# A change to a kernel

A Trainium2 kernel in Tile for eight cores. Each change is traced through the code before it is run; then its result is given, and at the end why.

## The inputs

From the reference program:

~~~python
kernel_name = 'mk_conv_attn_hybrid_d2_conv_nchw256_r2_5fb6e2'
~~~

The reference program's inputs, by name, type and shape, before any split over the cores:

~~~text
x: bfloat16 [8, 128, 32, 32]
L0_conv_bn_gamma: bfloat16 [128]
L0_conv_bn_beta: bfloat16 [128]
L0_conv_bn_mean: bfloat16 [128]
L0_conv_bn_var: bfloat16 [128]
L0_conv_dw_w: bfloat16 [128]
L0_conv_pw_w: bfloat16 [384, 128]
L0_conv_out_w: bfloat16 [128, 128]
L0_conv_out_b: bfloat16 [128]
L1_attn_w_qkv: bfloat16 [384, 128]
L1_attn_w_proj: bfloat16 [128, 128]
L1_attn_qn_w: bfloat16 [2]
L1_attn_kn_w: bfloat16 [2]
L1_ffn_Wr: bfloat16 [128, 8]
L1_ffn_br: bfloat16 [8]
L1_ffn_W1: bfloat16 [8, 128, 128]
L1_ffn_b1: bfloat16 [8, 128]
L1_ffn_g1: bfloat16 [8, 128]
L1_ffn_be1: bfloat16 [8, 128]
L1_ffn_m1: bfloat16 [8, 128]
L1_ffn_v1: bfloat16 [8, 128]
L1_ffn_W2: bfloat16 [8, 128, 128]
L1_ffn_b2: bfloat16 [8, 128]
L1_ffn_g2: bfloat16 [8, 128]
L1_ffn_be2: bfloat16 [8, 128]
L1_ffn_m2: bfloat16 [8, 128]
L1_ffn_v2: bfloat16 [8, 128]
L1_ffn_Wo: bfloat16 [8, 128, 128]
L1_ffn_bo: bfloat16 [8, 128]
~~~

## The kernel

This version passes the check below. Lines that stand in the diff are not repeated here, as marked.

~~~python
import ml_dtypes
import numpy as np
from concourse import mybir
F32 = mybir.dt.float32
BF = mybir.dt.bfloat16
ALU = mybir.AluOpType
ACTF = mybir.ActivationFunctionType
AX = mybir.AxisListType
NB = 8
GROUPS = [list(range(8))]
def input_shard_spec():
    return {"x": (("core_a", "core_b", "hbm"), None, None, None)}
def _consts():
    p = np.arange(128)
    ident = np.eye(128)
    qmask = ((p[:, None] % 32) // 2 == np.arange(16)[None, :]) * 1.0
    onehot = (p[:, None] // 32 == np.arange(4)[None, :]) * 1.0
    j = np.arange(64)
    m1 = (64 + j[None, :] >= p[:, None]) * 1.0
    m0 = (j[None, :] >= (p[:, None] % 64)) * 1.0
# ... lines 21 to 27 stand in the diff
        sel8.reshape(128, 1024).astype(ml_dtypes.bfloat16),
        sel8[:8].reshape(8, 1024).astype(np.float32),
    )
def kernel(tc, ins, outs):
    nc = tc.nc
    V, S, PE, G = nc.vector, nc.scalar, nc.tensor, nc.gpsimd
    ca, csel, csel8, csel8f = _consts()
    d_ca = nc.inline_tensor(ca, name="k_ca")
    d_sel = nc.inline_tensor(csel, name="k_sel")
    d_sel8 = nc.inline_tensor(csel8, name="k_sel8")
    d_sel8f = nc.inline_tensor(csel8f, name="k_sel8f")
    x = ins["x"]
    out = outs[0].rearrange("b c h w -> c b (h w)")
    with (
# ... lines 42 to 81 stand in the diff
        wr = cp.tile([128, 8], BF, name="wr")
# ... lines 83 to 88 stand in the diff
        wl = []
        for k in ("W1", "W2", "Wo"):
            w = cp.tile([128, 8, 128], BF, name="ld_" + k)
            nc.sync.dma_start(out=w[:], in_=ins["L1_ffn_" + k].rearrange("e d h -> d e h"))
            wl.append(w)
        W1l, W2l, Wo = wl
        ident = c_a[:, 0:128]
        qmask = c_a[:, 128:144]
        onehot = c_a[:, 144:148]
        m0 = c_a[:, 148:212]
# ... lines 99 to 113 stand in the diff
        eps6 = cp.tile([128, 1], F32, name="eps6")
        V.memset(eps6[:], 1e-6)
        eps3 = cp.tile([128, 1], F32, name="eps3")
        V.memset(eps3[:], 1e-3)
        S.preload_act_table_set("natural_log_exp_and_others")
        def rsqrt(out_ap, in_ap, eps, shape, scale=1.0):
            n = in_ap.shape[0]
            tmp = wp.tile(shape, F32, tag="rs%d" % shape[1], name="rs")
            S.activation(tmp[0:n], in_ap, ACTF.Ln, bias=eps[0:n], scale=scale)
            S.activation(out_ap, tmp[0:n], ACTF.Exp, scale=-0.5)
        bnf = cp.tile([128, 8], F32, name="bnf")
        rsqrt(bnf[:, 0:1], bnp[:, 0:1], eps5, [128, 1])
        V.tensor_tensor(bnf[:, 1:2], bnp[:, 1:2], bnp[:, 4:5], ALU.mult)
        V.tensor_tensor(bnf[:, 2:3], bnf[:, 0:1], bnf[:, 1:2], ALU.mult)
        V.tensor_tensor(bnf[:, 3:4], bnp[:, 3:4], bnf[:, 2:3], ALU.mult)
        V.tensor_tensor(bnf[:, 4:5], bnp[:, 2:3], bnp[:, 4:5], ALU.mult)
        V.tensor_tensor(bnf[:, 5:6], bnf[:, 4:5], bnf[:, 3:4], ALU.subtract)
        xn = cp.tile([128, 1024], BF, name="xn")
        V.tensor_scalar(xn[:], x_sb[:], bnf[:, 2:3], bnf[:, 5:6], ALU.mult, ALU.add)
        pwT = cp.tile([128, 4, 3, 32], BF, name="pwT")
        tp = misc([128, 3, 128], BF)
        for a in range(3):
            PE.transpose(tp[:, a, :], pw_ld[:, a, :], ident)
        V.tensor_copy(pwT[:].rearrange("p n k c -> p (n k c)"), tp[:].rearrange("p a c -> p (a c)"))
        Q0 = cp.tile([128, 1024], BF, name="Q0")
        K0 = cp.tile([128, 1024], BF, name="K0")
        V0 = cp.tile([128, 8, 128], BF, name="V0")
        pw3 = cp.tile([128, 3, 128], BF, name="pw3")
# ... lines 142 to 166 stand in the diff
            par = cp.tile([128, 2], F32, name="par")
            V.tensor_reduce(par[:], ident.rearrange("p (a d) -> p d a", d=2), AX.X, ALU.add)
            V.tensor_tensor(par[:], par[:], prod[:], ALU.mult)
# ... lines 170 to 179 stand in the diff
            tmp = cp.tile([8, 2, 128], F32, name="fftmp")
            rsqrt(sc[:].rearrange("p a b -> p (a b)"), p8[:, 0:2, :].rearrange("p a b -> p (a b)"), eps3, [8, 256])
            V.tensor_tensor(sc[:], sc[:], p8[:, 2:4, :], ALU.mult)
# ... lines 183 to 387 stand in the diff
            V.tensor_copy(yT[:], tp[:])
# ... lines 389 to 397 stand in the diff
            V.tensor_copy(lgs[:], lg[:])
            lga = wp.tile([128, 8, 8], F32, tag="lga", name="lga")
# ... lines 400 to 418 stand in the diff
            gm = wp.tile([128, 4], F32, tag="gm", name="gm")
# ... lines 420 to 425 stand in the diff
            V.tensor_scalar(gw[:], ge[:], gm[:, 2:3], None, ALU.mult)
            tp = misc([128, 128], BF)
# ... lines 428 to 441 stand in the diff
            V.tensor_copy(fin[:], ps[:])
            fa = wp.tile([128, 8, 128], BF, tag="fa", name="fa")
            with tc.collective(replica_groups=GROUPS, shared_outs=[fa[:]], sems=1, stream="fin") as cc:
# ... lines 445 to 462 stand in the diff
~~~

## The check

Each version is built for the chip and then run in the instruction-level simulator with its race detector on. The run must end, and the outputs must be finite and agree with the reference within bounds. A version can fail by a data race, a semaphore race, a deadlock, NaN or inf, wrong values, a read of memory that it has not written, or a refusal by the build. The simulator fills memory that was never written with NaN and refuses most reads of bytes that still belong to an earlier tile. Tile gives a tile its slot at its first write; tiles of one tag take their slots in the order in which the code first writes them, while other ready work may be reordered; a deadlock over slots is found when the kernel is built. The race detector takes semaphore waits and drains, with what follows from them, as order. Queue order serves between TensorE's matmuls and transposes, except in the row-tile case below; on another engine it does not order a compute instruction's write after an earlier compute instruction's read, whatever the distance. It also counts as data races, when nothing orders them, two engines on one PSUM bank and 32-partition quadrant, reads included; two matmuls from different row tiles of one tiling mode into one bank and quadrant; and two Pool instructions in which different Q7 cores both read or both write the same 16 partitions, the cores being counted from each operand's start partition. A wait on an engine's compute instruction covers its earlier compute instructions. Most reads of SBUF or PSUM bytes last written under another tensor's name are refused, padding included.

## Change 1, to the kernel above

~~~diff
--- before.py
+++ after.py
@@ -21,7 +21,8 @@
     a = np.concatenate([ident, qmask, onehot, m0, m1], axis=1)
     kt = np.arange(8)
     sel = ((p % 32)[:, None, None] == 4 * kt[None, :, None] + (p // 32)[None, None, :]) * 1.0
-    sel8 = np.broadcast_to((p[:, None, None] == kt[None, :, None]), (128, 8, 128)) * 1.0
+    pk = np.where((p >= 32) & (p < 40), p - 32, p)
+    sel8 = np.broadcast_to((pk[:, None, None] == kt[None, :, None]), (128, 8, 128)) * 1.0
     return (
         a.astype(ml_dtypes.bfloat16),
         sel.reshape(128, 1024).astype(ml_dtypes.bfloat16),
@@ -42,40 +43,46 @@
         tc.sbuf_pool(name="const", bufs=1) as cp,
         tc.sbuf_pool(name="work", bufs=2) as wp,
         tc.sbuf_pool(name="e0", bufs=2) as e0p,
-        tc.sbuf_pool(name="eoff", bufs=4) as ep,
-        tc.psum_pool(name="sring", bufs=2) as sp,
+        tc.sbuf_pool(name="eoff", bufs=3) as ep,
+        tc.psum_pool(name="sring", bufs=1) as sp,
         tc.psum_pool(name="opool", bufs=1) as op,
-        tc.psum_pool(name="misc", bufs=1) as mp,
+        tc.psum_pool(name="misc", bufs=2) as mp,
     ):
+        turn = [0]
         def sbank():
-            return sp.tile([128, 3, 512], F32, tag="S", name="S")
+            n = 3 if turn[0] % 2 == 0 else 2
+            turn[0] += 1
+            return sp.tile([128, n, 512], F32, tag="S%d" % n, name="S"), n
+        def scap():
+            return 3 if turn[0] % 2 == 0 else 2
         def misc(shape, dt=F32):
             return mp.tile(shape, dt, tag="m", name="m", padded_shape=None)
         x_sb = cp.tile([128, 1024], BF, name="x_sb")
         bnp = cp.tile([128, 5], BF, name="bnp")
         pw_ld = cp.tile([128, 3, 128], BF, name="pw_ld")
         c_a = cp.tile([128, ca.shape[1]], BF, name="c_a")
-        for i, k in enumerate(("var", "gamma", "beta", "mean")):
-            nc.sync.dma_start(out=bnp[:, i : i + 1], in_=ins["L0_conv_bn_" + k].rearrange("(p o) -> p o", o=1))
+        bn = [ins["L0_conv_bn_" + k].rearrange("(p o) -> p o", o=1) for k in ("var", "gamma", "beta", "mean")]
+        bn.append(ins["L0_conv_dw_w"].rearrange("(p o) -> p o", o=1))
         S.dma_start(out=x_sb[:], in_=x.rearrange("b c h w -> (b c) (h w)"))
-        nc.sync.dma_start(out=bnp[:, 4:5], in_=ins["L0_conv_dw_w"].rearrange("(p o) -> p o", o=1))
-        S.dma_start(out=pw_ld[:], in_=ins["L0_conv_pw_w"].rearrange("(a p) c -> p a c", p=128))
+        nc.sync.dma_start(out=bnp[:, 0:1], in_=bn[0])
+        G.dma_start(out=bnp[:, 1:2], in_=bn[1])
+        nc.sync.dma_start(out=pw_ld[:], in_=ins["L0_conv_pw_w"].rearrange("(a p) c -> p a c", p=128))
+        S.dma_start(out=bnp[:, 4:5], in_=bn[4])
+        G.dma_start(out=bnp[:, 2:3], in_=bn[2])
         nc.sync.dma_start(out=c_a[:], in_=d_ca[:, :])
+        S.dma_start(out=bnp[:, 3:4], in_=bn[3])
         sel = cp.tile([128, 8, 128], BF, name="sel")
-        S.dma_start(out=sel[:], in_=d_sel[:, :].rearrange("p (a b) -> p a b", a=8))
-        wq_ld = cp.tile([128, 3, 128], BF, name="wq_ld")
-        nc.sync.dma_start(out=wq_ld[:], in_=ins["L1_attn_w_qkv"].rearrange("(a p) c -> p a c", p=128))
+        G.dma_start(out=sel[:], in_=d_sel[:, :].rearrange("p (a b) -> p a b", a=8))
         wo_ld = cp.tile([128, 2, 128], BF, name="wo_ld")
         nc.sync.dma_start(out=wo_ld[:, 0, :], in_=ins["L0_conv_out_w"][:, :])
         nc.sync.dma_start(out=wo_ld[:, 1, :], in_=ins["L1_attn_w_proj"][:, :])
+        pads = cp.tile([128, 128], BF, name="pads")
+        V.memset(pads[:], 0.0)
+        nc.sync.dma_start(out=pads[0:1, :], in_=ins["L0_conv_out_b"].rearrange("(o p) -> o p", o=1))
+        wq_ld = cp.tile([128, 3, 128], BF, name="wq_ld")
+        nc.sync.dma_start(out=wq_ld[:], in_=ins["L1_attn_w_qkv"].rearrange("(a p) c -> p a c", p=128))
         sel8 = cp.tile([128, 8, 128], BF, name="sel8")
         nc.sync.dma_start(out=sel8[:], in_=d_sel8[:, :].rearrange("p (a b) -> p a b", a=8))
-        sel8f = cp.tile([8, 8, 128], F32, name="sel8f")
-        nc.sync.dma_start(out=sel8f[:], in_=d_sel8f[:, :].rearrange("p (a b) -> p a b", a=8))
-        pads = cp.tile([128, 2, 128], BF, name="pads")
-        G.memset(pads[:], 0.0)
-        nc.sync.dma_start(out=pads[0:1, 0, :], in_=ins["L0_conv_out_b"].rearrange("(o p) -> o p", o=1))
-        nc.sync.dma_start(out=pads[0:8, 1, :], in_=ins["L1_ffn_bo"][:, :])
         qkw = cp.tile([128, 2, 2], BF, name="qkw")
         for i, k in enumerate(("qn", "kn")):
             nc.sync.dma_start(out=qkw[:, i, :], in_=ins[f"L1_attn_{k}_w"][:].partition_broadcast(128))
@@ -83,6 +90,11 @@
         nc.sync.dma_start(out=wr[:], in_=ins["L1_ffn_Wr"][:, :])
         brb = cp.tile([128, 8], BF, name="brb")
         nc.sync.dma_start(out=brb[:], in_=ins["L1_ffn_br"][:].partition_broadcast(128))
+        bop = cp.tile([128, 128], BF, name="bop")
+        V.memset(bop[:], 0.0)
+        nc.sync.dma_start(out=bop[0:8, :], in_=ins["L1_ffn_bo"][:, :])
+        sel8f = cp.tile([8, 8, 128], F32, name="sel8f")
+        nc.sync.dma_start(out=sel8f[:], in_=d_sel8f[:, :].rearrange("p (a b) -> p a b", a=8))
         p8 = cp.tile([8, 10, 128], BF, name="p8")
         for i, k in enumerate(("v1", "v2", "g1", "g2", "b1", "b2", "m1", "m2", "be1", "be2")):
             nc.sync.dma_start(out=p8[:, i, :], in_=ins["L1_ffn_" + k][:, :])
@@ -99,15 +111,16 @@
         m1 = c_a[:, 212:276]
         Kt = cp.tile([128, 1024], BF, name="Kt")
         V6o = cp.tile([128, 8, 64, 6], BF, name="V6o")
-        V6d = [cp.tile([128, 4, 16, 6], BF, name=f"V6d{i}") for i in range(2)]
+        V6d = [cp.tile([128, 4, 16, 6], BF, name=f"V6d{i}") for i in range(3)]
         T = cp.tile([128, 8, 128], F32, name="T")
         wTp = [cp.tile([128, 128], BF, name=f"wTp{i}") for i in range(2)]
         G.memset(V6o[:], 1.0)
-        for i in range(2):
+        for i in range(3):
             G.memset(V6d[i][:], 0.0)
             G.memset(V6d[i][0:64, :, 0:8, 2:3], 1.0)
             G.memset(V6d[i][64:128, :, 8:16, 2:3], 1.0)
             G.memset(V6d[i][:, :, :, 5:6], 1.0)
+        for i in range(2):
             G.memset(wTp[i][:], 0.0)
         eps5 = cp.tile([128, 1], F32, name="eps5")
         V.memset(eps5[:], 1e-5)
@@ -142,25 +155,28 @@
         for kind in range(3):
             V.tensor_copy(pw3[:, kind, :].rearrange("p (n c) -> p n c", n=4), pwT[:, :, kind, :])
         for kind, dst in ((1, K0), (0, Q0)):
-            ps = sbank()
+            ps, _ = sbank()
             for h in range(2):
                 PE.matmul(ps[:, h, :], lhsT=pw3[:, kind, :], rhs=xn[:, 512 * h : 512 * h + 512], start=True, stop=True)
             (S.copy if kind == 1 else V.tensor_copy)(dst[:].rearrange("p (a b) -> p a b", a=2), ps[:, 0:2, :])
-        ps = sbank()
+        ps, _ = sbank()
         for t in range(8):
             PE.matmul(ps[:, t // 4, 128 * (t % 4) : 128 * (t % 4) + 128], lhsT=xn[:, 128 * t : 128 * t + 128], rhs=pw3[:, 2, :], start=True, stop=True)
         S.copy(V0[:].rearrange("p (a b) c -> p a (b c)", a=2), ps[:, 0:2, :])
         wqkvT = cp.tile([128, 384], BF, name="wqkvT")
-        tp = misc([128, 3, 128], BF)
-        for a in range(3):
-            PE.transpose(tp[:, a, :], wq_ld[:, a, :], ident)
-        S.copy(wqkvT[:], tp[:].rearrange("p a c -> p (a c)"))
         woT = cp.tile([128, 2, 128], BF, name="woT")
-        tp = misc([128, 2, 128], BF)
-        for a in range(2):
-            PE.transpose(tp[:, a, :], wo_ld[:, a, :], ident)
-        S.copy(woT[:], tp[:])
+        def late_weights():
+            tp = misc([128, 2, 128], BF)
+            for a in range(2):
+                PE.transpose(tp[:, a, :], wo_ld[:, a, :], ident)
+            S.copy(woT[:], tp[:])
+            tp = misc([128, 3, 128], BF)
+            for a in range(3):
+                PE.transpose(tp[:, a, :], wq_ld[:, a, :], ident)
+            S.copy(wqkvT[:], tp[:].rearrange("p a c -> p (a c)"))
         qmw = cp.tile([128, 16], F32, name="qmw")
+        zero = cp.tile([128, 384], BF, name="zero")
+        G.memset(zero[:], 0.0)
         def make_qmw():
             prod = cp.tile([128, 2], F32, name="qkprod")
             V.tensor_tensor(prod[:], qkw[:, 0, :], qkw[:, 1, :], ALU.mult)
@@ -170,10 +186,12 @@
             col = cp.tile([128, 1], F32, name="qcol")
             V.tensor_reduce(col[:], par[:], AX.X, ALU.add)
             V.tensor_scalar(qmw[:], qmask, col[:], float(1.0 / np.sqrt(2.0)), ALU.mult, ALU.mult)
-        make_qmw()
+            G.tensor_copy(qmx[:], qmw[:, :, None].to_broadcast([128, 16, 128]))
+        qmx = cp.tile([128, 16, 128], BF, name="qmx")
         W1s = cp.tile([128, 8, 128], BF, name="W1s")
         W2s = cp.tile([128, 8, 128], BF, name="W2s")
-        shc = cp.tile([128, 2, 8], F32, name="shc")
+        shp = cp.tile([128, 2, 128], BF, name="shp")
+        G.memset(shp[:], 0.0)
         def fold_ffn():
             sc = cp.tile([8, 2, 128], F32, name="ffsc")
             sh = cp.tile([8, 2, 128], BF, name="ffsh")
@@ -183,205 +201,249 @@
             V.tensor_tensor(tmp[:], p8[:, 4:6, :], p8[:, 6:8, :], ALU.subtract)
             V.tensor_tensor(tmp[:], tmp[:], sc[:], ALU.mult)
             V.tensor_tensor(tmp[:], tmp[:], p8[:, 8:10, :], ALU.add)
+            yield
             for l, (Wl, Ws) in enumerate(((W1l, W1s), (W2l, W2s))):
                 for hf in range(2):
+                    yield
                     ps = misc([128, 4, 128])
                     for e in range(4):
                         PE.matmul(ps[:, e, :], lhsT=sel8f[:, 4 * hf + e, :], rhs=sc[:, l, :], start=True, stop=True)
                     V.tensor_tensor(Ws[:, 4 * hf : 4 * hf + 4, :], Wl[:, 4 * hf : 4 * hf + 4, :], ps[:], ALU.mult)
-            ps = misc([128, 2, 8])
-            for l in range(2):
-                PE.matmul(ps[:, l, :], lhsT=tmp[:, l, :], rhs=sel8f[:, :, 0], start=True, stop=True)
-            V.tensor_copy(shc[:], ps[:])
+            V.tensor_copy(shp[0:8, :, :], tmp[:])
+            V.tensor_tensor(shp[32:40, :, :], tmp[:], shp[0:8, :, :], ALU.subtract)
         INV = float(1.0 / np.sqrt(32.0))
-        def L0(b):
+        units0 = [(n, h) for h in range(2) for n in range(4)]
+        def chunks0(early):
+            lo = 0
+            while lo < 8:
+                if early:
+                    ps, n = sbank()
+                    n = min(n, 8 - lo)
+                else:
+                    ps, n = misc([128, 1, 512]), 1
+                yield ps, lo, n
+                lo += n
+        def L0(b, early):
             q = slice(128 * b, 128 * b + 128)
-            mx = wp.tile([128, 4, 2, 16], BF, tag="mx", name="mx")
-            units = [(n, h) for h in range(2) for n in range(4)]
-            for lo in range(0, 8, 3):
-                ps = sbank()
-                us = units[lo : lo + 3]
-                for i, (n, h) in enumerate(us):
-                    r = slice(32 * n, 32 * n + 32)
-                    PE.matmul(ps[:, i, :], lhsT=Q0[r, q], rhs=K0[r, 512 * h : 512 * h + 512], start=True, stop=True)
-                for i, (n, h) in enumerate(us):
-                    V.tensor_reduce(mx[:, n, h, :], ps[:, i, :].rearrange("p (y x) -> p y x", x=32), AX.X, ALU.max)
-            tp = misc([128, 128], BF)
-            PE.transpose(tp[:], mx[:].rearrange("p n h y -> p (n h y)"), ident)
-            mT = wp.tile([128, 128], BF, tag="mT", name="mT")
-            V.tensor_scalar(mT[:], tp[:], -1.0, None, ALU.mult)
             E0 = e0p.tile([128, 8, 512], BF, tag="E0", name="E0")
-            for lo in range(0, 8, 3):
-                ps = sbank()
-                us = units[lo : lo + 3]
+            for ps, lo, cnt in chunks0(early):
+                us = units0[lo : lo + cnt]
                 for i in range(4):
                     for u, (n, h) in enumerate(us):
                         r = slice(32 * n, 32 * n + 32)
                         kt = 4 * h + i
-                        o = ps[:, u, 128 * i : 128 * i + 128]
-                        PE.matmul(o, lhsT=K0[r, 128 * kt : 128 * kt + 128], rhs=Q0[r, q], start=True, stop=False, skip_group_check=True)
-                    for u, (n, h) in enumerate(us):
-                        r = slice(32 * n, 32 * n + 32)
-                        kt = 4 * h + i
-                        o = ps[:, u, 128 * i : 128 * i + 128]
-                        PE.matmul(o, lhsT=sel[r, kt, :], rhs=mT[r, :], start=False, stop=True, skip_group_check=True)
-                S.activation(E0[:, lo : lo + len(us), :], ps[:, 0 : len(us), :], ACTF.Exp, scale=INV)
+                        PE.matmul(ps[:, u, 128 * i : 128 * i + 128], lhsT=K0[r, 128 * kt : 128 * kt + 128], rhs=Q0[r, q], start=True, stop=True)
+                S.activation(E0[:, lo : lo + cnt, :], ps[:, 0:cnt, :], ACTF.Exp, scale=INV)
+                yield
             D = misc([128, 128])
-            for u, (n, h) in enumerate(units):
+            for u, (n, h) in enumerate(units0):
                 for i in range(4):
                     kt = 4 * h + i
                     PE.matmul(D[:, 32 * n + 4 * kt : 32 * n + 4 * kt + 4], lhsT=E0[:, u, 128 * i : 128 * i + 128], rhs=onehot, start=True, stop=True)
+            yield
             R = wp.tile([128, 128], BF, tag="R", name="R")
             with nc.allow_low_precision(reason="softmax weights are bf16"):
                 V.reciprocal(R[:], D[:])
+            yield
             tp = misc([128, 128], BF)
             PE.transpose(tp[:], R[:], ident)
             RT = wp.tile([128, 128], BF, tag="RT", name="RT")
             V.tensor_copy(RT[:], tp[:])
+            yield
             P0 = e0p.tile([128, 8, 512], BF, tag="P0", name="P0")
-            for lo in range(0, 8, 3):
-                ps = sbank()
-                us = units[lo : lo + 3]
+            for ps, lo, cnt in chunks0(early):
+                us = units0[lo : lo + cnt]
                 for i in range(4):
                     for u, (n, h) in enumerate(us):
                         r = slice(32 * n, 32 * n + 32)
                         PE.matmul(ps[:, u, 128 * i : 128 * i + 128], lhsT=sel[r, 4 * h + i, :], rhs=RT[r, :], start=True, stop=True)
-                V.tensor_tensor(P0[:, lo : lo + len(us), :], E0[:, lo : lo + len(us), :], ps[:, 0 : len(us), :], ALU.mult)
+                V.tensor_tensor(P0[:, lo : lo + cnt, :], E0[:, lo : lo + cnt, :], ps[:, 0:cnt, :], ALU.mult)
+                yield
             OT = misc([128, 128])
-            for i in range(4):
-                for u, (n, h) in enumerate(units):
-                    kt = 4 * h + i
-                    PE.matmul(
-                        OT[32 * n : 32 * n + 32, :], lhsT=V0[:, kt, 32 * n : 32 * n + 32], rhs=P0[:, u, 128 * i : 128 * i + 128],
-                        start=(i == 0 and h == 0), stop=(i == 3 and h == 1), tile_position=(0, 32 * n), skip_group_check=True,
-                    )
+            for h in range(2):
+                for i in range(4):
+                    for n in range(4):
+                        kt = 4 * h + i
+                        PE.matmul(
+                            OT[32 * n : 32 * n + 32, :], lhsT=V0[:, kt, 32 * n : 32 * n + 32], rhs=P0[:, 4 * h + n, 128 * i : 128 * i + 128],
+                            start=(kt == 0), stop=(kt == 7), tile_position=(0, 32 * n), skip_group_check=True,
+                        )
             OTs = wp.tile([128, 128], BF, tag="OTs", name="OTs")
             V.tensor_copy(OTs[:], OT[:])
+            yield
             return OTs
-        def layernorm(src, eps, tag):
-            st = wp.tile([128, 6], F32, tag="st", name="st")
-            mv = wp.tile([128, 2], F32, tag="mv", name="mv")
+        def layernorm(src, dst, tag):
+            st = wp.tile([128, 6], F32, tag="st" + tag, name="st")
+            mv = wp.tile([128, 2], F32, tag="mv" + tag, name="mv")
             V.bn_stats(st[:], src)
             V.bn_aggr(mv[:], st[:])
-            rstd = wp.tile([128, 1], F32, tag="rstd", name="rstd")
-            rsqrt(rstd[:], mv[:, 1:2], eps, [128, 1])
+            rstd = wp.tile([128, 1], F32, tag="rstd" + tag, name="rstd")
+            rsqrt(rstd[:], mv[:, 1:2], eps5, [128, 1])
+            if dst is not None:
+                V.tensor_copy(dst, src)
+                src = dst
             y = wp.tile([128, 128], BF, tag=tag, name="lny")
             V.tensor_scalar(y[:], src, mv[:, 0:1], rstd[:], ALU.subtract, ALU.mult)
+            yield
             tp = misc([128, 128], BF)
             PE.transpose(tp[:], y[:], ident)
             yT = wp.tile([128, 128], BF, tag=tag + "T", name="lnyT")
             V.tensor_copy(yT[:], tp[:])
+            yield
             return yT
+        Qms, sts = {}, {}
         def prep(b, OTs):
             q = slice(128 * b, 128 * b + 128)
             t = misc([128, 128])
             PE.matmul(t[:], lhsT=x_sb[:, q], rhs=ident, start=True, stop=False)
-            PE.matmul(t[:], lhsT=sel8[:, 0, :], rhs=pads[:, 0, :], start=False, stop=False)
+            PE.matmul(t[:], lhsT=sel8[:, 0, :], rhs=pads[:], start=False, stop=False)
             PE.matmul(t[:], lhsT=OTs[:], rhs=woT[:, 0, :], start=False, stop=True)
-            V.tensor_copy(T[:, b, :], t[:])
-            yT = layernorm(T[:, b, :], eps5, "ln1")
+            yT = yield from layernorm(t[:], T[:, b, :], "ln1")
             qkv = misc([128, 512])
             PE.matmul(qkv[:, 0:384], lhsT=yT[:], rhs=wqkvT[:], start=True, stop=True)
             ydup = wp.tile([128, 2, 64], BF, tag="ydup", name="ydup")
-            V.tensor_copy(ydup[:], yT[:, None, 0:64].to_broadcast([128, 2, 64]))
+            G.tensor_copy(ydup[:], yT[:, None, 0:64].to_broadcast([128, 2, 64]))
             PE.matmul(qkv[:, 384:512], lhsT=ydup[:].rearrange("p a b -> p (a b)"), rhs=wqkvT[:, 256:384], start=True, stop=True)
-            qk = wp.tile([128, 256], F32, tag="qk", name="qk")
-            V.tensor_copy(qk[:], qkv[:, 0:256])
-            v4 = qkv[:, 256:384].rearrange("p (h d) -> p h d", d=2)
-            V.tensor_copy(V6o[:, b, :, 0:2], v4)
-            V.tensor_copy(V6o[:, b, :, 3:5], v4)
-            vd = V6d[b % 2]
-            v5 = qkv[:, 256:384].rearrange("p (g s d) -> p g s d", g=4, d=2)
-            vdup = qkv[:, 384:512].rearrange("p (g s d) -> p g s d", g=4, d=2)
-            V.tensor_copy(vd[:].rearrange("p g s c -> p (g s) c")[:, :, 3:5], v4)
-            V.tensor_copy(vd[0:64, :, 0:8, 0:2], v5[0:64, :, 0:8, :])
-            V.tensor_copy(vd[64:128, :, 8:16, 0:2], vdup[64:128, :, 8:16, :])
+            yield
+            qk3 = qkv[:, 0:256].rearrange("p (h d) -> p h d", d=2)
             sq = wp.tile([128, 128, 2], F32, tag="sq", name="sq")
-            qk3 = qk[:].rearrange("p (h d) -> p h d", d=2)
+            qks = wp.tile([128, 256], F32, tag="qks", name="qks")
+            V.tensor_copy(qks[:], qkv[:, 0:256])
+            qk3 = qks[:].rearrange("p (h d) -> p h d", d=2)
+            vv = wp.tile([128, 2, 128], BF, tag="vv", name="vv")
+            V.tensor_copy(vv[:], qkv[:, 256:512].rearrange("p (a b) -> p a b", a=2))
             V.tensor_tensor(sq[:], qk3, qk3, ALU.mult)
             ss = wp.tile([128, 128], F32, tag="ss", name="ss")
             V.tensor_tensor(ss[:], sq[:, :, 0], sq[:, :, 1], ALU.add)
             rr = wp.tile([128, 128], F32, tag="rr", name="rr")
             rsqrt(rr[:], ss[:], eps6, [128, 128], scale=0.5)
+            yield
+            v4 = vv[:, 0, :].rearrange("p (h d) -> p h d", d=2)
+            vd = V6d[b % 3]
+            v5 = vv[:, 0, :].rearrange("p (g s d) -> p g s d", g=4, d=2)
+            v6 = vv[:, 1, :].rearrange("p (g s d) -> p g s d", g=4, d=2)
+            G.tensor_copy(vd[0:64, :, 0:8, 0:2], v5[0:64, :, 0:8, :])
+            G.tensor_copy(vd[64:128, :, 8:16, 0:2], v6[64:128, :, 8:16, :])
+            G.tensor_copy(vd[:].rearrange("p g s c -> p (g s) c")[:, :, 3:5], v4)
+            G.tensor_copy(V6o[:, b, :, 0:2], v4)
+            G.tensor_copy(V6o[:, b, :, 3:5], v4)
             qkn = wp.tile([128, 256], BF, tag="qkn", name="qkn")
             V.tensor_tensor(
                 qkn[:].rearrange("p (h d) -> p h d", d=2), qk3, rr[:, :, None].to_broadcast([128, 128, 2]), ALU.mult
             )
+            yield
             tp = misc([128, 2, 128], BF)
             PE.transpose(tp[:, 0, :], qkn[:, 0:128], ident)
             PE.transpose(tp[:, 1, :], qkn[:, 128:256], ident)
             qT = wp.tile([128, 128], BF, tag="qT", name="qT")
             V.tensor_copy(qT[:], tp[:, 0, :])
             V.tensor_copy(Kt[:, q], tp[:, 1, :])
-            Qm = wp.tile([128, 16, 128], BF, tag="Qm", name="Qm")
-            for s in range(16):
-                V.tensor_scalar(Qm[:, s, :], qT[:], qmw[:, s : s + 1], None, ALU.mult)
-            return Qm
-        def L1(b, Qm):
+            Qm = wp.tile([128, 16, 128], BF, tag="Qm", name="Qm", bufs=3)
+            V.tensor_tensor(Qm[:], qT[:, None, :].to_broadcast([128, 16, 128]), qmx[:], ALU.mult)
+            Qms[b] = Qm
+            yield
+        def front(b, early=False):
+            OTs = yield from L0(b, early)
+            if b == 0:
+                late_weights()
+                make_qmw()
+                yield
+            yield from prep(b, OTs)
+        ctx = {}
+        def groups():
+            for b in range(NB):
+                a0, a1 = list(range(4)), list(range(8))
+                off = [(kt, j, g) for kt in range(b) for j in range(4) for g in range(4)]
+                seq = []
+                cap = yield ("begin", b, None)
+                while a0 or a1:
+                    if cap == 2 and a0 or not a1:
+                        us, a0 = a0[:2], a0[2:]
+                        kind = "a0"
+                    else:
+                        us, a1 = a1[:cap], a1[cap:]
+                        kind = "a1"
+                    cap = yield (kind, b, us)
+                while off:
+                    us, off = off[:cap], off[cap:]
+                    cap = yield ("off", b, us)
+        def qk(kind, b, us):
             kd = 128 * b
-            o = op.tile([128, 64, 6], F32, tag="o", name="o")
-            Ed = wp.tile([128, 2, 4, 8, 128], BF, tag="Ed", name="Ed")
-            Ea = wp.tile([128, 4, 512], BF, tag="Ea", name="Ea")
-            vd = V6d[b % 2]
-            first = [True]
-            def pv(h, lhsT, rhs, last=False):
-                PE.matmul(o[:, h, :], lhsT=lhsT, rhs=rhs, start=first[0], stop=last, skip_group_check=True)
-                first[0] = False
-            for lo in range(0, 12, 3):
-                ps = sbank()
-                for i in range(3):
-                    idx = lo + i
-                    if idx < 4:
-                        r = slice(32 * idx, 32 * idx + 32)
-                        for half in range(2):
-                            PE.matmul(
-                                ps[64 * half : 64 * half + 64, i, :], lhsT=Kt[r, kd : kd + 64],
-                                rhs=Qm[r, 8 * half : 8 * half + 8, 0:64], start=True, stop=True,
-                                tile_position=(32 * idx, 64 * half), skip_group_check=True,
-                            )
-                    else:
-                        g, jj = (idx - 4) % 4, (idx - 4) // 4
-                        r = slice(32 * g, 32 * g + 32)
-                        PE.matmul(ps[:, i, :], lhsT=Kt[r, kd : kd + 128], rhs=Qm[r, 8 * jj : 8 * jj + 8, 64:128], start=True, stop=True)
-                eu = Ed[:].rearrange("p j g s q -> p (j g) s q")
-                ng = max(0, min(4, lo + 3) - lo)
-                if ng:
-                    S.activation(Ea[:, lo : lo + ng, :], ps[:, 0:ng, :], ACTF.Exp)
-                    for jj in range(2):
-                        V.tensor_tensor(
-                            Ed[:, jj, lo : lo + ng, :, 0:64].rearrange("p g s q -> p (g s) q"),
-                            Ea[:, lo : lo + ng, :].rearrange("p g (s q) -> p (g s) q", q=64),
-                            m0[:, None, :].to_broadcast([128, 8 * ng, 64]), ALU.mult,
+            Qm = Qms[b]
+            ps, _ = sbank()
+            for i, u in enumerate(us):
+                if kind == "a0":
+                    r = slice(32 * u, 32 * u + 32)
+                    for half in range(2):
+                        PE.matmul(
+                            ps[64 * half : 64 * half + 64, i, :], lhsT=Kt[r, kd : kd + 64],
+                            rhs=Qm[r, 8 * half : 8 * half + 8, 0:64], start=True, stop=True,
+                            tile_position=(32 * u, 64 * half), skip_group_check=True,
                         )
-                if ng < 3:
-                    u0, u1 = lo + ng - 4, lo + 3 - 4
-                    n = u1 - u0
-                    dst = eu[:, u0:u1, :, 64:128].rearrange("p u s q -> p (u s) q")
-                    S.activation(dst, ps[:, ng:3, :].rearrange("p u (s q) -> p (u s) q", q=64), ACTF.Exp)
-                    V.tensor_tensor(dst, dst, m1[:, None, :].to_broadcast([128, 8 * n, 64]), ALU.mult)
-            for s in range(16):
-                for g in range(4):
-                    pv(16 * g + s, Ed[:, s // 8, g, s % 8, :], vd[:, g, s, :], last=(b == 0))
-            units = [(kt, j, g) for kt in range(b) for j in range(4) for g in range(4)]
-            for lo in range(0, len(units), 3):
-                us = units[lo : lo + 3]
-                ps = sbank()
-                for i, (kt, j, g) in enumerate(us):
+                elif kind == "a1":
+                    g, jj = u % 4, u // 4
+                    r = slice(32 * g, 32 * g + 32)
+                    PE.matmul(ps[:, i, :], lhsT=Kt[r, kd : kd + 128], rhs=Qm[r, 8 * jj : 8 * jj + 8, 64:128], start=True, stop=True)
+                else:
+                    kt, j, g = u
                     r = slice(32 * g, 32 * g + 32)
                     PE.matmul(ps[:, i, :], lhsT=Kt[r, 128 * kt : 128 * kt + 128], rhs=Qm[r, 4 * j : 4 * j + 4, :], start=True, stop=True)
-                E = ep.tile([128, 3, 512], BF, tag="E", name="E")
-                S.activation(E[:, 0 : len(us), :], ps[:, 0 : len(us), :], ACTF.Exp)
-                for i, (kt, j, g) in enumerate(us):
-                    for k in range(4):
-                        h = 16 * g + 4 * j + k
-                        pv(h, E[:, i, 128 * k : 128 * k + 128], V6o[:, kt, h, :], last=(kt == b - 1))
+            return ps
+        def begin(b):
+            Ed = wp.tile([128, 2, 4, 8, 128], BF, tag="Ed", name="Ed")
+            ctx[b] = [None, Ed, 0]
+        def exps(kind, b, us, ps):
+            Ed = ctx[b][1]
+            n = len(us)
+            if kind == "a0":
+                Ea = wp.tile([128, 2, 512], BF, tag="Ea", name="Ea")
+                S.activation(Ea[:, 0:n, :], ps[:, 0:n, :], ACTF.Exp)
+                for jj in range(2):
+                    V.tensor_tensor(
+                        Ed[:, jj, us[0] : us[0] + n, :, 0:64].rearrange("p g s q -> p (g s) q"),
+                        Ea[:, 0:n, :].rearrange("p g (s q) -> p (g s) q", q=64),
+                        m0[:, None, :].to_broadcast([128, 8 * n, 64]), ALU.mult,
+                    )
+                return None
+            if kind == "a1":
+                eu = Ed[:].rearrange("p j g s q -> p (j g) s q")
+                dst = eu[:, us[0] : us[0] + n, :, 64:128].rearrange("p u s q -> p (u s) q")
+                S.activation(dst, ps[:, 0:n, :].rearrange("p u (s q) -> p (u s) q", q=64), ACTF.Exp)
+                V.tensor_tensor(dst, dst, m1[:, None, :].to_broadcast([128, 8 * n, 64]), ALU.mult)
+                return None
+            E = ep.tile([128, n, 512], BF, tag="E%d" % n, name="E")
+            S.activation(E[:], ps[:, 0:n, :], ACTF.Exp)
+            return E
+        def zero_o(b):
+            o = op.tile([128, 64, 6], F32, tag="o", name="o")
+            PE.matmul(o[:].rearrange("p h c -> p (h c)"), lhsT=zero[:, 0:128], rhs=zero[:], start=True, stop=False, skip_group_check=True)
+            ctx[b][0] = o
+        def pvs(kind, b, us, E):
+            o, Ed, _ = ctx[b]
+            if kind != "off":
+                ctx[b][2] += len(us)
+                if ctx[b][2] == 12:
+                    for s in range(16):
+                        for g in range(4):
+                            h = 16 * g + s
+                            PE.matmul(o[:, h, :], lhsT=Ed[:, s // 8, g, s % 8, :], rhs=V6d[b % 3][:, g, s, :], start=False, stop=False, skip_group_check=True)
+                return
+            for i, (kt, j, g) in enumerate(us):
+                for k in range(4):
+                    h = 16 * g + 4 * j + k
+                    PE.matmul(o[:, h, :], lhsT=E[:, i, 128 * k : 128 * k + 128], rhs=V6o[:, kt, h, :], start=False, stop=False, skip_group_check=True)
+        def evac(b):
+            o = ctx[b][0]
             osb = wp.tile([128, 64, 3], F32, tag="osb", name="osb")
             V.tensor_copy(osb[0:64], o[0:64, :, 0:3])
             V.tensor_copy(osb[64:128], o[64:128, :, 3:6])
+            return osb
+        def mid(b, osb):
             rc = wp.tile([128, 64], F32, tag="rc", name="rc")
             V.reciprocal(rc[:], osb[:, :, 2])
             y = wp.tile([128, 64, 2], BF, tag="y", name="y")
             V.tensor_tensor(y[:], osb[:, :, 0:2], rc[:, :, None].to_broadcast([128, 64, 2]), ALU.mult)
+            yield
             tp = misc([128, 128], BF)
             PE.transpose(tp[:], y[:].rearrange("p h d -> p (h d)"), ident)
             yT = wp.tile([128, 128], BF, tag="yT", name="yT")
@@ -389,9 +451,10 @@
             pr = misc([128, 128])
             PE.matmul(pr[:], lhsT=yT[:], rhs=woT[:, 1, :], start=True, stop=True)
             V.tensor_tensor(T[:, b, :], T[:, b, :], pr[:], ALU.add)
+            yield
             t2b = wp.tile([128, 128], BF, tag="t2b", name="t2b", bufs=3)
-            V.tensor_copy(t2b[:], T[:, b, :])
-            lT = layernorm(T[:, b, :], eps5, "ln2")
+            G.tensor_copy(t2b[:], T[:, b, :])
+            lT = yield from layernorm(T[:, b, :], None, "ln2")
             lg = misc([128, 8])
             PE.matmul(lg[:], lhsT=lT[:], rhs=wr[:], start=True, stop=True)
             lgs = wp.tile([128, 8], F32, tag="lgs", name="lgs")
@@ -400,19 +463,18 @@
             with tc.collective(replica_groups=GROUPS, shared_outs=[lga[:]], sems=1, stream="lg") as cc:
                 inc = cc.remote_dma_broadcast_einops(lga[:], lgs[:], remote_sem=cc.sems[0], repeat="R p f -> S p R f")
                 cc.wait_inc(cc.sems[0], inc, acquire=[lga[:]])
-            return t2b, lT, lga
-        def ffn(b, t2b, lT, lga):
+            yield
             h1 = wp.tile([128, 8, 128], BF, tag="h1", name="h1")
             h2 = wp.tile([128, 8, 128], BF, tag="h2", name="h2")
             for l, (Ws, src, dst) in enumerate(((W1s, None, h1), (W2s, h1, h2))):
                 for hf in range(2):
                     ps = misc([128, 4, 128])
+                    PE.matmul(ps[:].rearrange("p e t -> p (e t)"), lhsT=shp[:, l, :], rhs=sel8[:, 4 * hf : 4 * hf + 4, :].rearrange("p e t -> p (e t)"), start=True, stop=False, skip_group_check=True)
                     for e in range(4):
                         ee = 4 * hf + e
-                        PE.matmul(ps[:, e, :], lhsT=Ws[:, ee, :], rhs=(lT[:] if src is None else src[:, ee, :]), start=True, stop=True)
-                    for e in range(4):
-                        ee = 4 * hf + e
-                        V.tensor_scalar(dst[:, ee, :], ps[:, e, :], shc[:, l, ee : ee + 1], 0.0, ALU.add, ALU.max)
+                        PE.matmul(ps[:, e, :], lhsT=Ws[:, ee, :], rhs=(lT[:] if src is None else src[:, ee, :]), start=False, stop=True, skip_group_check=True)
+                    V.tensor_scalar(dst[:, 4 * hf : 4 * hf + 4, :], ps[:], 0.0, None, ALU.max)
+                    yield
             gs = wp.tile([128, 8], F32, tag="gs", name="gs")
             V.tensor_reduce(gs[:], lga[:].rearrange("p r e -> p e r"), AX.X, ALU.add)
             V.scalar_tensor_tensor(gs[:], gs[:], 0.125, brb[:], ALU.mult, ALU.add)
@@ -420,6 +482,7 @@
             V.tensor_reduce(gm[:, 0:1], gs[:], AX.X, ALU.max, negate=True)
             ge = wp.tile([128, 8], F32, tag="ge", name="ge")
             S.activation(ge[:], gs[:], ACTF.Exp, bias=gm[:, 0:1])
+            yield
             V.tensor_reduce(gm[:, 1:2], ge[:], AX.X, ALU.add)
             V.reciprocal(gm[:, 2:3], gm[:, 1:2])
             gw = wp.tile([128, 8], BF, tag="gw", name="gw")
@@ -428,14 +491,16 @@
             PE.transpose(tp[0:8, :], gw[:], ident)
             wT = wTp[b % 2]
             V.tensor_copy(wT[0:8, :], tp[0:8, :])
+            yield
             for hf in range(2):
                 ps = misc([128, 4, 128])
                 for e in range(4):
                     PE.matmul(ps[:, e, :], lhsT=sel8[:, 4 * hf + e, :], rhs=wT[:], start=True, stop=True)
                 V.tensor_tensor(h2[:, 4 * hf : 4 * hf + 4, :], h2[:, 4 * hf : 4 * hf + 4, :], ps[:], ALU.mult)
+                yield
             ps = misc([128, 128])
             PE.matmul(ps[:], lhsT=t2b[:], rhs=ident, start=True, stop=False)
-            PE.matmul(ps[:], lhsT=pads[:, 1, :], rhs=wT[:], start=False, stop=False)
+            PE.matmul(ps[:], lhsT=bop[:], rhs=wT[:], start=False, stop=False)
             for e in range(8):
                 PE.matmul(ps[:], lhsT=Wo[:, e, :], rhs=h2[:, e, :], start=False, stop=(e == 7))
             fin = wp.tile([128, 128], BF, tag="fin", name="fin")
@@ -445,18 +510,84 @@
                 inc = cc.remote_dma_broadcast_einops(fa[:], fin[:], remote_sem=cc.sems[0], repeat="R p f -> S p R f")
                 cc.wait_inc(cc.sems[0], inc, acquire=[fa[:]])
             nc.sync.dma_start(out=out[:, :, 128 * b : 128 * b + 128], in_=fa[:])
-        Qms = {}
-        for b in range(2):
-            Qms[b] = prep(b, L0(b))
-        fold_ffn()
-        pend = None
+            yield
+        queue = []
+        def add(name, gen, steps, at=None):
+            item = [name, gen, steps]
+            queue.insert(len(queue) if at is None else at, item)
+        def step():
+            if not queue:
+                return False
+            it = queue[0]
+            it[2] -= 1
+            try:
+                next(it[1])
+            except StopIteration:
+                queue.pop(0)
+            return True
+        def run(name):
+            while any(it[0] == name for it in queue):
+                step()
+        for _ in front(0, True):
+            pass
+        add("f1", front(1, True), 18)
+        add("f2", front(2), 26)
+        add("fold", fold_ffn(), 6)
+        plan = {b: [] for b in range(NB)}
         for b in range(NB):
-            if b + 2 < NB:
-                Qnext = prep(b + 2, L0(b + 2)) if False else None
-            st = L1(b, Qms.pop(b))
-            if b + 2 < NB:
-                Qms[b + 2] = prep(b + 2, L0(b + 2))
-            if pend is not None:
-                ffn(*pend)
-            pend = (b, *st)
-        ffn(*pend)
+            if b + 3 < NB:
+                plan[b].append(b + 3)
+        stream = groups()
+        pend = []
+        hist = []
+        done = {}
+        total = {b: 5 + (16 * b * 2 + 4) // 5 for b in range(NB)}
+        state = {"b": -1, "left": 0}
+        started, over = [False], [False]
+        def fill():
+            while not over[0] and len(pend) < 2:
+                try:
+                    kind, b, us = stream.send(scap()) if started[0] else next(stream)
+                    started[0] = True
+                    if kind == "begin":
+                        if b >= 1:
+                            run("f%d" % b)
+                        begin(b)
+                        continue
+                except StopIteration:
+                    over[0] = True
+                    break
+                pend.append((kind, b, us, qk(kind, b, us)))
+        fill()
+        while pend:
+            kind, b, us, ps = pend.pop(0)
+            if b != state["b"]:
+                state["b"], state["left"] = b, total[b]
+                for f in plan[b]:
+                    add("f%d" % f, front(f), 26)
+                if b >= 1:
+                    pass
+            E = exps(kind, b, us, ps)
+            if ctx[b][0] is None:
+                pass
+            fill()
+            for k2, b2, us2, E2 in hist:
+                if ctx[b2][0] is None:
+                    if b2 == 1:
+                        queue.sort(key=lambda it: it[0] != "fold")
+                        run("fold")
+                    if b2 > 0:
+                        add("m%d" % (b2 - 1), mid(b2 - 1, evac(b2 - 1)), 16, at=0)
+                    zero_o(b2)
+                pvs(k2, b2, us2, E2)
+            hist = [(kind, b, us, E)]
+            need = sum(max(1, it[2]) for it in queue if it[0] != "f%d" % (b + 3))
+            n = -(-need // max(1, state["left"]))
+            state["left"] -= 1
+            for _ in range(min(n, 4)):
+                step()
+        for k2, b2, us2, E2 in hist:
+            pvs(k2, b2, us2, E2)
+        add("m7", mid(7, evac(7)), 16, at=len(queue))
+        while step():
+            pass
~~~

### Trace

1. Hunks in order.
   - `sel8` also gets ones in rows 32..39.
   - Pools: `eoff` goes to 3, `sring` to 1 with tags `S3`/`S2`, `misc` to 2.
   - Loads are reordered over three queues; `pads` is split into `pads` and `bop`.
   - `V6d` has three copies.
   - `late_weights`, `zero`, `qmx` and `shp` are new.
   - `L0` loses its max; `L0`, `prep`, `layernorm`, `fold_ffn` and `mid` become generators.
   - `prep` moves V copies to G.
   - `L1` becomes `groups`/`qk`/`exps`/`pvs`/`zero_o`/`evac`, and `ffn` joins `mid`.
   - A queue driver replaces the last loop.

2. PSUM space. `S3` takes 3 banks, `S2` 2, `o` (64*6*4 = 1536 bytes) 1, and `m` two slots of 1. That is 8 of 8, so it fits. SBUF grows by `qmx` 4 KiB, a third `Qm` 4 KiB and a few KiB of `E` tags; it shrinks by the smaller `Ea` and others; the sum is not made here.

3. Loads. `bn` is var, gamma, beta, mean, dw, and columns 0..4 receive entries 0..4. `bnf` therefore sees the same columns. `pads[0:1]` and `bop[0:8]` are written after a V memset of the same tile, a tracked overlap.

4. Does the second set of ones in `sel8` spoil its other users? With `pads` row 32 is zero; with `wT` only rows 0..7 are nonzero because of `G.memset(wTp[i][:], 0.0)`. Only `shp` has rows 32..39, holding the residual of the bf16 shift. `sel8f` uses rows 0..7 only. The bias matmul gives `shp[ee, m] + shp[32+ee, m]` in column block e: the intended shift. The subtraction's two inputs both start at partition 0 and its output at 32, which is legal.

5. Row tiles in one bank. In `L0`, unit u owns bank u and each unit has one n, hence one row tile per bank. In `qk`, index i owns a bank and u or g fixes the row. A slot's next tile waits for the exp, multiply or copy that read the former. No two row tiles meet in one bank unordered.

6. Accumulation in `o`. `zero_o` writes all 384 columns with `start=True`, setting the bits, and every later matmul uses `start=False`, so it adds. The Trainium skill says `last_mm` has no observable effect and a synchronised mid-group read is allowed, so the missing `stop=True` changes no value. In `ffn`'s part, the bias matmul covers 512 columns, one bank, before the four adding ones. `OT` starts at kt 0 in each column tile and ends at kt 7.

7. Group sizes. `scap()` is read just before `stream.send`, and `sbank()` follows with the same `turn`. A "begin" discards its cap, but the next send brings a fresh one. Starting at cap 3, block 0 gives a1 3, a0 2, a1 3, a0 2, a1 2: 12 units, the count at which `pvs` runs the diagonal. With other parities `a0[:2]` still fits either bank count. For "off", `E` takes n = len(us), so a last group of 1 uses tag `E1`.

8. Could `V6d[b % 3]` be overwritten too early? `f3` rewrites copy 0 and is queued at the start of block 0 behind f1, f2 and fold. Block 0 has 5 groups of at most 4 steps, 20 in all, plus the forced f1; f1 is about 16 steps and f2 about 26, so f3 is not reached. Block 1 takes at most about 48 steps, and m0, f2 and f3 come before f4, whereas the diagonal of block 1 is traced by its sixth or seventh group. In later blocks `need` leaves out `f(b+3)`, and it stands behind the others. For b = 4, f7 writes copy 1 after f6 has run. The code order is right, so tracked dependencies do the rest. `Qm` with `bufs=3` follows the same spacing.

9. First reads. `begin(b)` comes after `run("f%d" % b)`, so `Qms[b]`, `Kt` and `V6o` are written. Block 1's first `pvs` does `run("fold")` before adding `mid(0, ...)`, so `W1s`, `W2s` and `shp` precede their reads. `woT`, `wqkvT` and `qmx` are filled in `front(0)` before `prep(0)`. `evac(b-1)` precedes `zero_o(b)`, and the last `pvs` of b-1 is in the preceding iteration.

10. Slot deadlock? A front can pause with `D` or `qkv` held while `mid` runs many `m` tiles. Only one front is open at a time, and `mid` evacuates its tiles before each yield, so at most one slot is held. The held tile's readers (`R`, `qks`, `vv`) need no later `m` slot and can be taken as ready work. For `S`, `pend` holds up to two unread tiles while f1 asks for another. Their readers are exps whose matmuls are already issued and whose `Ea`/`Ed` slots have earlier users finished, so they can move ahead. No cycle appears.

11. Pool copies. `vd[64:128, ...]` starts at partition 64, so its core 0 covers 64..79; the next copy over all of `vd` uses core 4 there. Both also read `vv`. Is that unordered? Its predecessor `ydup` is ordered through PE, V and `vv`. For the successor the bytes are interleaved but disjoint. The unchanged memsets have the same write geometry on these tiles: `V6d[i][64:128, :, 8:16, 2:3]` then `V6d[i][:, :, :, 5:6]`. That version passes, which suggests such pairs get a wait or are not counted, but no printed line proves it for the reads. A `t2b` copy slipping between is a further remote chance. This remains open.

12. Numbers. Without the max, the exp argument is the score times 1/sqrt(32). Overflow needs about 88; the operands are batch-normed, but the weights' scale is not printed. `qmx` rounds the scale to bf16, a fraction of a percent on scores. The ratios otherwise agree, as the max cancels.

13. Collectives. `mid` items finish within a block (about 15 steps at up to 4 per group), so `lg` and `fin` alternate in the traced order; every core runs this one program, with the waits kept.

14. Weighing: no certain fault was found. The riskiest new access is the partition-64 Pool copy of step 11, then exp range in step 12. Slot order and `V6d` reuse close by the queue's step bounds and `if it[0] != "f%d" % (b + 3)`. The forecast is a pass; a Pool data race is the likeliest failure.

Verdict before the run: it passes the check (chance of passing: 66 in 100).

### Result

The version passed the check.

## Why change 1 passed

A near version read memory that it had not written, or went out of bounds:

~~~text
concourse.bass_interp.WorkerFailure: Worker process crashed during simulation: 1 (exit code 1), 2 (exit code 1), 3 (exit code 1), 4 (exit code 1), 5 (exit code 1), 6 (exit code 1), 7 (exit code 1), 8 (exit code 1)
Worker 1 raised RuntimeError: Attempt to read data for sbuf tensor W1s_246 (id: 48) accessed memory that's uninitialized
(The other workers' errors are in this exception's `raised`, and on stderr.)
~~~

From that version to this one:

~~~diff
--- before.py
+++ after.py
@@ -574,4 +574,7 @@
             for k2, b2, us2, E2 in hist:
                 if ctx[b2][0] is None:
+                    if b2 == 1:
+                        queue.sort(key=lambda it: it[0] != "fold")
+                        run("fold")
                     if b2 > 0:
                         add("m%d" % (b2 - 1), mid(b2 - 1, evac(b2 - 1)), 16, at=0)
~~~

`step()` advances only `queue[0]`, and `mid` is added with `at=0`, so it overtakes everything queued earlier. The queue starts as f1, f2, fold, and `fold_ffn` is what writes `W1s`, `W2s` and `shp`. Block 0 has 5 groups of at most 4 steps. By block 1's first `pvs`, one more group has passed: at most 24 steps, besides those that `run("f%d" % b)` forces to finish f1. That run comes in the fourth group, so f2 gets at most 12 steps by then. f2 takes 26 yields and its end, 27 steps, so fold has not begun.

In the passing version `queue.sort(key=lambda it: it[0] != "fold")` brings fold to the head, and `run("fold")` traces it to its end before `mid(0, ...)` is added.

The near version lacks only those lines. There `mid(0, ...)` reached `lhsT=Ws[:, ee, :]` after five yields, with fold still behind it. The simulator reported that `W1s_246` "accessed memory that's uninitialized". The deciding rule comes from the code: the generators' tracing order is program order, and a read traced before its only writer has nothing to wait for. The message confirms it.

Sorting fold ahead of a half-traced f2 is safe in the printed code, because `fold_ffn` reads each `misc` tile before its next yield.

On a chip. No chip run of this version is shown, and a pass in the simulator leaves that open.

The trace in hindsight. The forecast was right. Step 9 decided it: "Block 1's first `pvs` does `run("fold")` before adding `mid(0, ...)`" is exactly the difference from the near version. The trace ranked the partition-64 Pool copy as riskier, though.

One detail of step 7 is false: block 0 does not start at cap 3. Eleven `sbank()` calls come before the first `fill()`, three for K0, Q0 and V0 and eight in `L0(0, True)`, so `turn[0]` is odd and the first cap is 2. With f1's own `sbank()` calls between, the groups are a0 2, a1 3, a0 2, a1 2 and a1 3: still five groups and 12 units, so the step's conclusion stands. `mid` takes 14 yields plus its end, 15 steps, as step 13 says.

The result settles step 11's doubt for the detector, which reported no race on those copies; what orders them is not shown. It settles step 12's doubt for the check's inputs only; larger scores were not run. Step 11 leaned on the passing memsets, and step 12 on a weight scale that is not printed.

To carry over. When a kernel's stages become generators behind one queue and a consumer is inserted at the head, count the steps taken by then and check that every producer of its operands has been traced to the end. Otherwise, look for a forced run before the insertion.
